# A change to a kernel

A Trainium2 kernel in raw Bass. Each change is traced through the code before it is run; then its result is given, and at the end why.

## The inputs

From the reference program:

~~~python
kernel_name = 'mk_hybrid_d2_jaxref_r8_2f9783'
~~~

The reference program's inputs, by name, type and shape:

~~~text
L0_attn_a_x: float32 [4, 512, 128]
L0_attn_a_w_qkv: float32 [128, 384]
L0_attn_a_w_proj: float32 [128, 128]
L0_attn_a_q_gamma: float32 [8]
L0_attn_a_q_beta: float32 [8]
L0_attn_a_k_gamma: float32 [8]
L0_attn_a_k_beta: float32 [8]
L0_attn_b_W_dq: float32 [128, 32]
L0_attn_b_W_uq: float32 [32, 128]
L0_attn_b_W_dkv: float32 [128, 32]
L0_attn_b_W_uk: float32 [32, 128]
L0_attn_b_W_uv: float32 [32, 128]
L0_attn_b_W_o: float32 [128, 128]
L0_ffn_Wqkv: float32 [6, 128, 3072]
L0_ffn_q_scale: float32 [6, 64]
L0_ffn_k_scale: float32 [6, 64]
L0_ffn_Wo: float32 [6, 1024, 128]
L0_ffn_ln_g: float32 [6, 128]
L0_ffn_ln_b: float32 [6, 128]
L0_ffn_W1: float32 [6, 128, 682]
L0_ffn_b1: float32 [6, 682]
L0_ffn_W2: float32 [6, 341, 128]
L0_ffn_b2: float32 [6, 128]
L1_attn_a_w_qkv: float32 [128, 384]
L1_attn_a_proj_matrix: float32 [16, 8, 32]
L1_attn_a_w_out: float32 [128, 128]
L1_attn_a_b_out: float32 [128]
L1_attn_b_w_qkv: float32 [3, 16, 8, 128]
L1_attn_b_w_o: float32 [128, 128]
L1_ffn_w_gate: int32 [384, 128]
L1_ffn_w_up: int32 [384, 128]
L1_ffn_w_down: int32 [128, 384]
~~~

## The kernel

This version passes the check below. Parts that the changes do not touch are left out, as marked.

~~~python
import numpy as np
from contextlib import ExitStack
import concourse.bass as bass
from concourse import mybir
from concourse.alu_op_type import AluOpType as ALU
F32 = mybir.dt.float32
BF16 = mybir.dt.bfloat16
I32 = mybir.dt.int32
ACT = mybir.ActivationFunctionType
AX = mybir.AxisListType
P = 128
BATCH, SEQ = 4, 512
TOK = BATCH * SEQ
EPS = 1e-5
DEPTH, HEADS, HD, WIN = 6, 16, 64, 32
# ... lines 16 to 18 left out
FF_ROWS = [min(P, FF - P * j) for j in range(3)]
TB = SEQ // P
KEYS = 2 * WIN
NEG = -1e30
SH, SD = 16, 8
SG = SH // 4
# ... lines 25 to 27 left out
        self.sem, self.counted, self.name = sem, counted, name
        self.start = counted.get(name, 0)
    def at(self, n):
        return n + self.start
# ... lines 32 to 36 left out
def constants():
# ... lines 38 to 56 left out
    band = np.concatenate([first] + [later] * 7, 1).astype(np.float32)
# ... lines 58 to 76 left out
        self.ident = sb(ctx, "ident", [P, P])
        self.ident16 = sb(ctx, "ident16", [P, P], BF16)
        self.mean_w = sb(ctx, "mean_w", [P, P])
        self.small = sb(ctx, "small", [P, 8])
        self.ps = ctx.enter_context(nc.psum_tensor("ps", [P, 8, 512], F32))
# ... lines 82 to 93 left out
        at = [start]
# ... lines 95 to 129 left out
def load_and_transpose(core):
    nc, d = core.nc, core.d
    loaded, loaded_id, made, turned, moved = core.events("ld_x", "ld_ident", "consts_made", "x_turned", "x_moved")
    with ExitStack() as ctx:
# ... lines 134 to 136 left out
        def _(sp):
            sp.dma_start(core.ident[:, :], d["identity"]).then_inc(loaded_id.sem, 16)
# ... lines 139 to 146 left out
        def _(pe):
            pe.wait_ge(loaded_id.sem, 16)
            pe.wait_ge(loaded.sem, 16)
            for k in range(TOK // P):
                bank = k // 4 % 4
                last = pe.transpose(core.ps[:, bank, k % 4 * P:k % 4 * P + P], xt[:, k, :], core.ident[:, :])
# ... lines 153 to 155 left out
        def _(dve):
            dve.wait_ge(loaded_id.sem, 16)
            dve.tensor_copy(core.ident16[:, :], core.ident[:, :])
# ... lines 159 to 166 left out
WINDOWS = SEQ // WIN
# ... lines 168 to 170 left out
def local_block(core, attention):
    nc, d, x, z, ps = core.nc, core.d, core.x, core.z, core.ps
    ev = core.events
    pj_ready, tq_ready, tk_ready, s_ready, vp_ready, av_ready = ev(
        "pj_ready", "tq_ready", "tk_ready", "s_ready", "vp_ready", "av_ready")
    zt_ready, mean_ready, var_ready, gate_ready, value_ready, w2_ready = ev(
        "zt_ready", "mean_ready", "var_ready", "gate_ready", "value_ready", "w2_ready")
    sq_done, q_kept, ln_done, inv_done, exp_done, v_kept, band_set = ev("sq_done", "q_kept", "ln_done", "inv_done", "exp_done", "v_kept", "band_set")
    z_kept, fsq_done, fln_done, frs_done, gate_kept, gelu_done = ev("z_kept", "fsq_done", "fln_done", "frs_done", "gate_kept", "gelu_done")
    rope_done, ss_done, ssc_done, k_kept, max_done, den_done, recip_done, pturned = ev(
        "rope_done", "ss_done", "ssc_done", "k_kept", "max_done", "den_done", "recip_done", "pturned")
    tables_done, z_attn, fc_done, bias_mm, bias_done, fh_done, fm_done, z_ffn = ev(
        "tables_done", "z_attn", "fc_done", "bias_mm", "bias_done", "fh_done", "fm_done", "z_ffn")
    sum_done, qkr_done, pn_done, xs_done, fs_done, cleared = ev("sum_done", "qkr_done", "pn_done", "xs_done", "fs_done", "cleared")
    l_mean, l_centred, l_squared, l_var, l_ln, l_rstd, l_z = ev("n_mean", "n_centred", "n_squared", "n_var", "n_ln", "n_rstd", "n_done")
    ld_tables, ld_ffc, *ld_w = ev(
        "ld_tables", "ld_ffc", "ld_wq_even", "ld_wq_odd", "ld_wvo_even", "ld_wvo_odd", "ld_ff_even", "ld_ff_odd")
# ... lines 188 to 194 stand in the diff
        return m if 0 <= m < STEPS else None
    def row_of(turn):
        return slice(turn % BATCH * SEQ, turn % BATCH * SEQ + SEQ)
    def ff_turn(k, at):
        turn, s = divmod(k - at, STEPS_A_TURN)
        return turn - 1 if s == 0 and 0 <= turn - 1 < TURNS else None
    early, late = core.region(*EARLY), core.region(*LATE)
    wq0, wvo0 = early("wq", [P, 2 * INNER]), early("wvo", [P, 4, 4 * P])
# ... lines 203 to 207 left out
    bandf = early("bandf", [P, 2, TB * KEYS])
    band = early("band", [P, TB * KEYS], BF16)
    wq1, wvo1 = early("wq", [P, 2 * INNER]), early("wvo", [P, 4, 4 * P])
    rope1 = early("rope", [P, 2, TB, 2 * HD])
    wq, wvo, rope = (wq0, wq1), (wvo0, wvo1), (rope0, rope1)
    ra = late("ra", [P, 2, 2, 512])
    rb = late("rb", [P, 2, 512])
    qkr = late("qkr", [P, 2, 2, 512])
    kt = late("kt", [P, 8, WIN + SEQ])
# ... lines 217 to 221 left out
    ssq = late("ssq", [P, 2, 16])
    inv = late("inv", [P, 2, 16])
    qt = late("qt", [P, 2, 4 * TB, WIN])
    pr = late("pr", [P, 2, 8, KEYS])
    neg = late("neg", [P, 2, 8])
    den = late("den", [P, 2, 8])
    rden = late("rden", [P, 2, 8])
    pn = late("pn", [P, 2, 8, KEYS])
# ... lines 230 to 239 left out
        return next((b for b, at in LN_AT.items() if at == k - lag), None)
# ... lines 241 to 246 left out
    def sync(sp):
# ... lines 248 to 254 left out
        def load_wvo(l):
            sp.dma_start(wvo[l % 2][:, :, :], core.wvo[l].rearrange("p (j c) -> p j c", j=4)).then_inc(ld_wvo[l % 2].sem, 16)
        for k in range(-PRE, N_STEPS):
            if k == -PRE:
# ... lines 259 to 268 left out
                sp.dma_start(bandf[:, :, :], d["band"].rearrange("p (v c) -> p v c", v=2)).then_inc(ld_tables.sem, 16)
# ... lines 270 to 293 left out
    def gpsimd(pool):
# ... lines 295 to 299 left out
        for k in range(-PRE, N_STEPS):
# ... lines 301 to 308 left out
            if k == 0:
                attention.all_free(pool)
                pool.memset(kt[:, :, 0:WIN], 0.0).then_inc(cleared.sem, 1)
# ... lines 312 to 325 left out
            if m is not None:
# ... lines 327 to 330 left out
                pool.tensor_tensor(qkr[:, m % 2, :, :].rearrange("p s (h c) -> p (s h) c", c=HD),
                                   ra[:, m % 2, :, :].rearrange("p s (h c) -> p (s h) c", c=HD),
                                   inv[:, m % 2, :, None].to_broadcast([P, 16, HD]), ALU.mult).then_inc(qkr_done.sem, 1)
            turn, s = divmod(k, STEPS_A_TURN)
            if s == 2 and 2 <= turn + 1 < TURNS:
# ... lines 336 to 341 left out
                pool.wait_ge(qkr_done.sem, qkr_done.at(k - LAG_TR + 1))
# ... lines 343 to 345 left out
            if m is not None:
# ... lines 347 to 349 left out
                pool.tensor_tensor(pn[:, m % 2, :, :], pr[:, m % 2, :, :], rden[:, m % 2, :, None].to_broadcast([P, 8, KEYS]), ALU.mult).then_inc(pn_done.sem, 1)
            yield
    def tensor(pe):
# ... lines 353 to 362 left out
        def gate(a, j):
            l = a // BATCH
            at = FF + FF_AT[j]
            pe.matmul(FB[0:FF_ROWS[j], :], w1[:, l % 2, at:at + FF_ROWS[j]], fh[:, :], start=True, stop=True).then_inc(gate_ready.sem, 1)
        def value(a, j):
            l = a // BATCH
            at = FF_AT[j]
            pe.matmul(FB[0:FF_ROWS[j], :], w1[:, l % 2, at:at + FF_ROWS[j]], fh[:, :], start=True, stop=True).then_inc(value_ready.sem, 1)
        for k in range(-PRE, N_STEPS):
# ... lines 372 to 389 left out
            m = item(k, 0)
            if m is not None:
                turn, s = divmod(m, STEPS_A_TURN)
                l = turn // BATCH
                t, up = divmod(s, 2)
# ... lines 395 to 400 left out
                for qk in range(2):
                    at = qk * INNER + up * 512
                    last = pe.matmul(PJ[:, qk, :], xs[:, turn % 2, t * P:t * P + P], wq[l % 2][:, at:at + 512], start=True, stop=True)
                last.then_inc(pj_ready.sem, 1)
            if (a := ff_turn(k, 10)) is not None:
                pe.wait_ge(fm_done.sem, fm_done.at(3 * a + 2))
                value(a, 2)
            m = item(k, LAG_S)
            if m is not None:
# ... lines 410 to 429 stand in the diff
                pe.matmul(FB, core.mean_w[:, :], fq[:, :], start=True, stop=True).then_inc(var_ready.sem, 1)
            m = item(k, 0)
            if m is not None:
                values(2 * m)
# ... lines 434 to 439 stand in the diff
                t, up = divmod(s, 2)
                pe.wait_ge(pturned.sem, pturned.at(m + 1))
                pe.wait_ge(v_kept.sem, v_kept.at(turn * WINDOWS + 4 * t + 4))
                if s == 0 and turn:
                    pe.wait_ge(z_kept.sem, z_kept.at(turn))
                for i in range(2):
                    for half in (1, 0):
                        for w in range(TB):
# ... lines 448 to 450 left out
                            last = pe.matmul(PO[32 * w:32 * w + 32, t * P:t * P + P], pt[:, m % 2, i * TB + w, half, :], vs[:, v, 2 * up + i, :],
                                             start=up == 0 and i == 0 and half == 1, stop=up == 1 and i == 1 and half == 0, skip_group_check=True)
# ... lines 453 to 459 left out
            if (a := ff_turn(k, 11)) is not None:
                pe.wait_ge(fm_done.sem, fm_done.at(3 * a + 3))
                for j in range(3):
                    last = pe.matmul(FB, w2[0:FF_ROWS[j], a // BATCH % 2, j, :], fm[0:FF_ROWS[j], j, :], start=j == 0, stop=j == 2)
# ... lines 464 to 477 stand in the diff
                values(2 * m + 1)
            if (a := ff_turn(k, 3)) is not None:
                pe.wait_ge(z_kept.sem, z_kept.at(a + 1))
                if a:
# ... lines 482 to 484 left out
                for t in range(TB):
                    last = pe.transpose(FB[:, t * P:t * P + P], zt[:, t * P:t * P + P], core.ident[:, :])
                last.then_inc(zt_ready.sem, 1)
            if (a := ff_turn(k, 6)) is not None:
                if a % BATCH == 0:
# ... lines 490 to 493 left out
                    for half in range(2):
                        for j in range(3):
                            at = half * FF + FF_AT[j]
                            last = pe.matmul(FB[0:FF_ROWS[j], 3 * half + j:3 * half + j + 1], w1[:, l % 2, at:at + FF_ROWS[j]], ffc[:, 1, l:l + 1], start=True, stop=True, skip_group_check=True)
# ... lines 498 to 502 left out
    def scalar(act):
        def keep_values(n):
            turn, v = divmod(n, WINDOWS)
# ... lines 506 to 509 left out
            act.activation(vs[:, v, :, :].rearrange("p u c -> p (u c)"), VP, ACT.Copy).then_inc(v_kept.sem, 1)
        def keep_gate(a, j):
            rows = FF_ROWS[j]
# ... lines 513 to 515 left out
            act.activation(graw[0:rows, j, :], FB[0:rows, :], ACT.Identity, bias=ffb[0:rows, l % 2, 1, j:j + 1]).then_inc(gate_kept.sem, 1)
        for k in range(-PRE, N_STEPS):
# ... lines 518 to 520 left out
            if (b := ln_batch(k, 1)) is not None:
                act.wait_ge(l_var.sem, l_var.at(b + 1))
                act.activation(ln_tiles(b)[2], ln_bank(b), ACT.Ln, bias=core.small[:, EPS_COL:EPS_COL + 1]).then_inc(l_ln.sem, 1)
                act.wait_ge(l_ln.sem, l_ln.at(b + 1))
                act.activation(ln_tiles(b)[2], ln_tiles(b)[2], ACT.Exp, scale=-0.5).then_inc(l_rstd.sem, 1)
            if k == 0:
                attention.all_free(act)
            m = item(k, 0)
            if m is not None:
                act.wait_ge(pj_ready.sem, pj_ready.at(m + 1))
                if m:
                    act.wait_ge(ss_done.sem, ss_done.at(m))
                act.activation(sq[:, :, :], PJ, ACT.Square).then_inc(sq_done.sem, 1)
            if (a := ff_turn(k, 6)) is not None:
                act.wait_ge(var_ready.sem, var_ready.at(a + 1))
                act.activation(fq[:, :], FB, ACT.Ln, bias=core.small[:, EPS_COL:EPS_COL + 1]).then_inc(fln_done.sem, 1)
                act.wait_ge(fln_done.sem, fln_done.at(a + 1))
                act.activation(fq[:, :], fq[:, :], ACT.Exp, scale=-0.5).then_inc(frs_done.sem, 1)
# ... lines 539 to 544 left out
                act.preload_act_table_set("natural_log_exp_and_others")
            if m is not None:
                keep_values(2 * m)
            if (a := ff_turn(k, 3)) is not None:
                act.wait_ge(av_ready.sem, av_ready.at((a + 1) * STEPS_A_TURN))
# ... lines 550 to 572 stand in the diff
                if m >= 2:
                    act.wait_ge(qkr_done.sem, qkr_done.at(m - 1))
                act.activation(inv[:, m % 2, :], ssq[:, m % 2, :], ACT.Ln, scale=NORM_SCALE).then_inc(ln_done.sem, 1)
                keep_values(2 * m + 1)
            if (a := ff_turn(k, 8)) is not None:
# ... lines 578 to 583 left out
            if m is not None:
                act.wait_ge(ln_done.sem, ln_done.at(m + 1))
                act.activation(inv[:, m % 2, :], inv[:, m % 2, :], ACT.Exp, scale=-0.5, bias=core.small[:, LN_UP_COL:LN_UP_COL + 1]).then_inc(inv_done.sem, 1)
# ... lines 587 to 589 left out
    def vector(dve):
        def tables(l):
            for kind in range(2):
                dve.tensor_tensor(rope[l % 2][:, kind, :, :], base[:, kind, :, :],
                                  scales[:, l, kind, :, :, :].rearrange("p s e c -> p (s e c)")[:, None, :].to_broadcast([P, TB, 2 * HD]), ALU.mult).then_inc(tables_done.sem, 1)
        def product(a, j):
            rows, l = FF_ROWS[j], a // BATCH
            dve.wait_ge(value_ready.sem, value_ready.at(3 * a + j + 1))
            dve.wait_ge(gelu_done.sem, gelu_done.at(a + 1))
            dve.scalar_tensor_tensor(fm[0:rows, j, :], FB[0:rows, :], ffb[0:rows, l % 2, 0, j:j + 1], gl[0:rows, j, :], ALU.add, ALU.mult).then_inc(fm_done.sem, 1)
        for k in range(-PRE, N_STEPS):
# ... lines 601 to 610 left out
            if k == -6:
                dve.wait_ge(ld_tables.sem, ld_tables.at(16 * 11))
                dve.tensor_copy(band[:, :], bandf[:, 0, :]).then_inc(tables_done.sem, 1)
                tables(0)
            if k == 0:
                attention.all_free(dve)
# ... lines 617 to 623 stand in the diff
                if m >= 2:
                    dve.wait_ge(pn_done.sem, pn_done.at(m - 1))
                dve.reciprocal(rden[:, m % 2, :], den[:, m % 2, :]).then_inc(recip_done.sem, 1)
            m = item(k, 0)
            if m is not None:
                turn, s = divmod(m, STEPS_A_TURN)
# ... lines 630 to 635 left out
                if m >= 2:
                    dve.wait_ge(qkr_done.sem, qkr_done.at(m - 1))
                both = PJ.rearrange("p s (h c) -> p s h c", c=HD)
                table = rope[l % 2][:, 0, t, :].rearrange("p (s c) -> p s c", s=2)[:, :, None, :].to_broadcast([P, 2, 8, HD])
                dve.tensor_tensor(ra[:, m % 2, :, :].rearrange("p s (h c) -> p s h c", c=HD), both, table, ALU.mult)
                halves = PJ.rearrange("p s (h e c) -> p s h e c", h=8, e=2)[:, :, :, ::-1, :]
                tableh = rope[l % 2][:, 1, t, :].rearrange("p (s e c) -> p s e c", s=2, e=2)[:, :, None, :, :].to_broadcast([P, 2, 8, 2, HD // 2])
                dve.tensor_tensor(rb[:, :, :].rearrange("p s (h e c) -> p s h e c", h=8, e=2), halves, tableh, ALU.mult).then_inc(rope_done.sem, 1)
            if (a := ff_turn(k, 5)) is not None:
                dve.wait_ge(mean_ready.sem, mean_ready.at(a + 1))
                dve.tensor_tensor(fc[:, :], fs[:, :], FB, ALU.subtract).then_inc(fc_done.sem, 1)
            if (a := ff_turn(k, 6)) is not None:
# ... lines 648 to 652 left out
                if a % BATCH == 0:
                    dve.wait_ge(bias_mm.sem, bias_mm.at(l + 1))
                    sums = FB[:, 0:6].rearrange("p (s j) -> p s j", s=2)
# ... lines 656 to 658 left out
            if (a := ff_turn(k, 11)) is not None:
                l = a // BATCH
                dve.wait_ge(w2_ready.sem, w2_ready.at(a + 1))
                dve.scalar_tensor_tensor(z[:, row_of(a)], FB, ffc[:, 2, l:l + 1], z[:, row_of(a)], ALU.add, ALU.add).then_inc(z_ffn.sem, 1)
            if m is not None:
                if m >= 2:
                    dve.wait_ge(ln_done.sem, ln_done.at(m - 1))
                dve.tensor_reduce(ssq[:, m % 2, :], sq[:, :, :].rearrange("p s (h c) -> p (s h) c", c=HD), AX.X, ALU.add).then_inc(ss_done.sem, 1)
# ... lines 667 to 684 stand in the diff
                dve.tensor_reduce(den[:, m % 2, :], pr[:, m % 2, :, :], AX.X, ALU.add).then_inc(den_done.sem, 1)
            m = item(k, LAG_PN)
            if m is not None:
                dve.wait_ge(pn_done.sem, pn_done.at(m + 1))
# ... lines 689 to 693 left out
            turn, s = divmod(k, STEPS_A_TURN)
# ... lines 695 to 697 left out
    for e in (pj_ready, tq_ready, tk_ready, s_ready, av_ready, sq_done, q_kept, ln_done, inv_done, exp_done,
              rope_done, ss_done, ssc_done, k_kept, max_done, den_done, recip_done, pturned, sum_done, qkr_done, pn_done):
# ... lines 700 to 702 left out
    band_set.leave(STEPS - 1)
# ... lines 704 to 720 left out
    def early_free(eng):
        eng.wait_ge(vp_ready.sem, vp_ready.at(TURNS * WINDOWS))
        eng.wait_ge(rope_done.sem, rope_done.at(STEPS))
        eng.wait_ge(ss_done.sem, ss_done.at(STEPS))
        eng.wait_ge(band_set.sem, band_set.at(STEPS - 1))
# ... lines 726 to 740 left out
def load_output_weights(core, sp, wp, w, sem):
    rows = w.rearrange("(g j c) m -> j g c m", g=SG, j=4)
    for j in range(4):
        sp.dma_start(wp[32 * j:32 * j + 32, :], rows[j]).then_inc(sem, 16)
# ... lines 745 to 750 left out
def small_attention(core, kind, local=None, linear=None, source=None):
    nc, d, x, z, ps = core.nc, core.d, core.x, core.z, core.ps
# ... lines 753 to 780 left out
    squared, row_ln, row_rstd, latent_kept, q_kept, k_kept, qk_squared, qk_ln, qk_rstd = ev(
        "n_squared", "n_ln", "n_rstd", "sa_latent_kept", "sa_q_kept", "sa_k_kept", "sa_qk_squared", "sa_qk_ln", "sa_qk_rstd")
    exp_done, out_kept = ev("sa_exp_done", "sa_out_kept")
    x_summed, centred, row_done, v_kept, max_done, max_kept, mcut_done, out_normed, added = ev(
# ... lines 785 to 787 left out
    vw_mm, vw_kept_act, vw_kept_dve = ev("vw_mm", "vw_kept_act", "vw_kept_dve")
# ... lines 789 to 791 left out
    SLOT = PARTS * SD
    STACK_AT = (7, 9, 11)
    pieces = nc.dram_tensor(f"{kind}_pieces", (BATCH, PARTS, 2, P, SEQ), BF16, kind="Internal").ap()
    if kind == "norm":
        core.wvo = nc.dram_tensor("wvo_scratch", (DEPTH, P, 4 * 4 * P), F32, kind="Internal").ap()
# ... lines 797 to 837 left out
    ou = (heads_only if kind == "plain" else side)("ou", [P, 2, SEQ])
    qs, ks = (qs0, qs1), (ks0, ks1)
    on = out[:, 0, :]
    turned, compact = (out[:, 1 + i, :].rearrange("p (t c) -> p t c", c=32) for i in range(2))
    if kind == "norm":
        wv = [pt[:, 2 + l, 0:INNER] for l in range(DEPTH)]
        wo = [pt[:, 2 + l, INNER:2 * INNER].rearrange("p (k c) -> p k c", c=P) for l in range(DEPTH)]
        wvo = [pt[:, i, :].rearrange("p (j c) -> p j c", j=4) for i in range(2)]
        wvt = [out[:, 2 * i:2 * i + 2, :].rearrange("p g (k c) -> p (g k) c", c=P) for i in range(2)]
    if kind == "norm":
        tmp = pt[:, 0, 0:4 * P].rearrange("p (s c) -> p s c", s=4)
    else:
        tmp = cut[:, :, :, :].rearrange("p a b c -> p (a b c)").bitcast(F32).rearrange("p (s c) -> p s c", c=P)
    mean = pt[:, 1, 0:2 * SH].rearrange("p (s h) -> p s h", s=2)
    by_channel = lambda a: a.rearrange("p s (c h) -> p s h c", c=SD)
    by_head = lambda a: a.rearrange("p s (h c) -> p s h c", c=SD)
    n_ld = {"norm": 2 + 4 + 4, "latent": 6 + 4, "plain": 3}[kind]
    if kind == "norm":
        with nc.Block() as block:
# ... lines 857 to 862 left out
            def _(sp):
                sp.dma_start(mean8[:, :], d["mean_of_8"]).then_inc(ld_w.sem, 16)
                sp.dma_start(tmp[:, 0:3, :], d[f"{n}_w_qkv"].rearrange("p (s c) -> p s c", s=3)).then_inc(ld_w.sem, 16)
                for col, name in enumerate(("q_gamma", "q_beta", "k_gamma", "k_beta")):
                    by_row = d[f"{n}_{name}"][:, None].to_broadcast([SD, SH])
                    sp.dma_start(gb[:, col:col + 1], by_row, allow_slow_non_contiguous=True).then_inc(ld_w.sem, 16)
                load_output_weights(core, sp, wp, d[f"{n}_w_proj"], ld_w.sem)
                for l in range(DEPTH):
                    sp.dma_start(wv[l], d["L0_ffn_Wqkv"][l, :, 2 * INNER:3 * INNER]).then_inc(ld_vw[l].sem, 16)
                    sp.dma_start(wo[l], d["L0_ffn_Wo"][l].rearrange("(k p) c -> p k c", p=P)).then_inc(ld_vw[l].sem, 16)
            @block.vector
            def _(dve):
                dve.wait_ge(ld_w.sem, ld_w.at(16 * n_ld))
                heads = tmp[:, 0:2, :].rearrange("p s (h c) -> p s h c", c=SD)
                dve.tensor_reduce(mean[:, :, :], heads, AX.X, ALU.add).then_inc(prep_dve.sem, 1)
# ... lines 878 to 880 left out
                dve.tensor_tensor(by_channel(w[:, 0:2, :]), by_head(tmp[:, 0:2, :]),
                                  mean[:, :, :, None].to_broadcast([P, 2, SH, SD]), ALU.subtract).then_inc(prep_dve.sem, 1)
                dve.tensor_copy(w[:, 2, :], tmp[:, 2, :])
                dve.tensor_scalar(gb[:, 0:2], gb[:, 0:2], scale, None, ALU.mult).then_inc(prep_dve.sem, 1)
    def sync(sp):
# ... lines 886 to 888 left out
        def stack(b, s, p, heads, done):
            rows = (qs, ks)[s][b % 2][SLOT * p:SLOT * p + SLOT, heads, :]
            if s == 0:
                of_part = pieces[b, p, 0].rearrange("(c h) t -> c h t", c=SD)[:, heads, :].rearrange("c h t -> c (h t)")
                sp.dma_start(rows, of_part[:, None, :].to_broadcast([SD, PARTS, rows.shape[1] * SEQ])).then_inc(done.sem, 16)
            else:
                all_parts = pieces[b, :, 1].rearrange("e (c h) t -> c e h t", c=SD)[:, :, heads, :].rearrange("c e h t -> c e (h t)")
                sp.dma_start(rows, all_parts).then_inc(done.sem, 16)
# ... lines 897 to 945 left out
    def gpsimd(pool):
        def cut_step(b, step):
            if step == 0:
                if kind == "norm":
                    pool.wait_ge(qk_ready.sem, qk_ready.at(b + 1))
                else:
                    pool.wait_ge(q_kept.sem, q_kept.at(b + 1))
                    pool.wait_ge(k_kept.sem, k_kept.at(b + 1))
# ... lines 954 to 962 left out
        def set_ones(par):
            rows = ks[par][:, :, :].rearrange("r h t -> r (h t)").bitcast(F32)
            pool.memset(rows, TWO_ONES).then_inc(ones_set.sem, 1)
# ... lines 966 to 1016 left out
    def tensor(pe):
# ... lines 1018 to 1025 left out
        def prepare(k):
            if (b := batch_at(k, -10)) is not None:
# ... lines 1028 to 1039 left out
                elif b:
                    pe.wait_ge(k_kept.sem, k_kept.at(b))
# ... lines 1042 to 1054 left out
            else:
# ... lines 1056 to 1058 left out
                if (b := batch_at(k, -6)) is not None:
                    pe.wait_ge(q_kept.sem, q_kept.at(b + 1))
                    pe.matmul(ROW, w[:, 1, :], hb[:, b % 2, :], start=True, stop=True).then_inc(k_mm.sem, 1)
            if (b := batch_at(k, 11)) is not None and b >= 2:
                if kind == "latent" and b + 1 < BATCH:
                    pe.wait_ge(q_kept.sem, q_kept.at(b + 2))
                elif b + 1 < BATCH:
                    pe.wait_ge(k_kept.sem, k_kept.at(b + 2))
                elif kind == "norm":
                    pe.wait_ge(qk_ln.sem, qk_ln.at(2 * b + 2))
                else:
                    pe.wait_ge(k_kept.sem, k_kept.at(b + 1))
                values(b)
            if kind == "latent" and (b := batch_at(k, -3)) is not None:
                pe.wait_ge(q_kept.sem, q_kept.at(b + 1))
# ... lines 1074 to 1085 left out
            if (b := batch_at(k, 0)) is not None and b < 2:
                if kind == "norm":
                    pe.wait_ge(qk_ln.sem, qk_ln.at(2 * b + 2))
                else:
                    pe.wait_ge(k_kept.sem, k_kept.at(b + 1))
                values(b)
        def scores(k, n_):
# ... lines 1093 to 1100 left out
            if i_ >= 3:
                pe.wait_ge(max_done.sem, max_done.at(i_ - 2))
# ... lines 1103 to 1127 left out
        for k in range(FIRST, LAST):
# ... lines 1129 to 1134 left out
            if kind == "plain" and k == FIRST + 5:
                pe.wait_ge(prep_dve.sem, prep_dve.at(3))
                pe.transpose(ROW[:, 0:P], tmp[:, 4, :], core.ident[:, :]).then_inc(prep_pe.sem, 1)
            hs, ht = head_at(k, 0), head_at(k, LAG)
            for n_ in range(NP):
                if hs is not None:
                    scores(hs, n_)
                if n_ == 1 and k % 4 == 0 and 0 <= k // 4 - 1 < ROW_GROUPS:
# ... lines 1143 to 1145 left out
                    pe.wait_ge(max_done.sem, max_done.at(4 * NP * (g + 1)))
                    if (before := group_at(k, 13)) is not None and before % SG == SG - 1:
                        pe.wait_ge(added.sem, added.at(before // SG + 1))
                    pe.matmul(ps[0:4 * TB, MISC_BANK, 0:P], nm[:, g % 2, :, :].rearrange("p h i -> p (h i)"), core.ident[:, :], start=True, stop=True).then_inc(mt_mm.sem, 1)
                if ht is not None:
                    turned_scores(ht, n_)
            for at, blocks in AV_AT.items():
                if (g := group_at(k, 4 + at)) is not None:
# ... lines 1154 to 1160 left out
                    for j in blocks:
                        off, cols = part[j]
                        for hh in range(4):
                            last = pe.matmul(ps[32 * hh:32 * hh + 32, AV_BANK, SEQ - cols:SEQ], va[:, g // SG % 2, j, 4 * (g % SG) + hh, :],
                                             pt[:, (4 * g + hh) % RING, off:off + cols], start=j == 0, stop=j == TB - 1, skip_group_check=True)
# ... lines 1166 to 1174 left out
            if (l := layer_at(k, TURN_VW)) is not None:
                pe.wait_ge(ld_vw[l].sem, ld_vw[l].at(32))
                if l:
                    pe.wait_ge(vw_kept_act.sem, vw_kept_act.at(2 * l - 1))
                    pe.wait_ge(vw_kept_dve.sem, vw_kept_dve.at(2 * l - 1))
                for c in range(8):
                    last = pe.transpose(ps[:, c // 4, c % 4 * P:c % 4 * P + P], wv[l][:, c * P:c * P + P], core.ident[:, :])
                last.then_inc(vw_mm.sem, 1)
            if (l := layer_at(k, MAKE_VW)) is not None:
                pe.wait_ge(vw_kept_act.sem, vw_kept_act.at(2 * l + 1))
                pe.wait_ge(vw_kept_dve.sem, vw_kept_dve.at(2 * l + 1))
                if l:
                    pe.wait_ge(vw_kept_act.sem, vw_kept_act.at(2 * l))
# ... lines 1188 to 1194 stand in the diff
            yield
    def scalar(act):
        ROW = ps[:, ROW_BANK, :]
        def keep_values(b):
            act.wait_ge(v_mm.sem, v_mm.at(b + 1))
            if b == 0:
# ... lines 1201 to 1203 left out
            act.activation(va[:, b % 2, :, :, 0:SD], ROW.rearrange("p (t h c) -> p t h c", t=TB, h=SH), ACT.Copy).then_inc(v_kept.sem, 1)
        def keep_maxima(g):
# ... lines 1206 to 1208 left out
            act.activation(mf[:, :], ps[0:4 * TB, MISC_BANK, 0:P], ACT.Copy).then_inc(max_kept.sem, 1)
        def prepare(k):
# ... lines 1211 to 1215 left out
            if (b := batch_at(k, -9)) is not None:
                act.wait_ge(var_mm.sem, var_mm.at(b + 1))
                act.activation(xq[:, 1, :], ROW, ACT.Ln, bias=core.small[:, EPS_COL:EPS_COL + 1]).then_inc(row_ln.sem, 1)
                act.wait_ge(row_ln.sem, row_ln.at(b + 1))
                act.activation(xq[:, 1, :], xq[:, 1, :], ACT.Exp, scale=-0.5).then_inc(row_rstd.sem, 1)
            if kind == "norm":
                if (b := batch_at(k, -7)) is not None:
                    act.wait_ge(q_mm.sem, q_mm.at(b + 1))
                    act.activation(xq[:, 0, :], ROW, ACT.Copy).then_inc(q_kept.sem, 1)
                if (b := batch_at(k, -6)) is not None:
                    act.wait_ge(k_mm.sem, k_mm.at(b + 1))
                    act.activation(xq[:, 1, :], ROW, ACT.Copy).then_inc(k_kept.sem, 1)
                if (b := batch_at(k, -5)) is not None:
                    act.wait_ge(k_kept.sem, k_kept.at(b + 1))
                    act.activation(x1[:, :, :], xq[:, :, :], ACT.Square).then_inc(qk_squared.sem, 1)
                if (b := batch_at(k, -4)) is not None:
                    act.wait_ge(qvar_mm.sem, qvar_mm.at(b + 1))
                    act.activation(xf[:, 0, :], ROW, ACT.Ln, bias=core.small[:, EPS_COL:EPS_COL + 1]).then_inc(qk_ln.sem, 1)
                if (b := batch_at(k, -3)) is not None:
                    act.wait_ge(kvar_mm.sem, kvar_mm.at(b + 1))
                    act.activation(xf[:, 1, :], ROW, ACT.Ln, bias=core.small[:, EPS_COL:EPS_COL + 1]).then_inc(qk_ln.sem, 1)
                    act.wait_ge(qk_ln.sem, qk_ln.at(2 * b + 2))
                    act.activation(xf[:, :, :], xf[:, :, :], ACT.Exp, scale=-0.5).then_inc(qk_rstd.sem, 1)
# ... lines 1239 to 1245 left out
            if kind != "norm":
                if (b := batch_at(k, -5 if kind == "latent" else -7)) is not None:
                    act.wait_ge(q_mm.sem, q_mm.at(b + 1))
                    act.activation(xf[:, 0, :], ROW, ACT.Copy, scale=scale).then_inc(q_kept.sem, 1)
                if (b := batch_at(k, -3 if kind == "latent" else -6)) is not None:
                    act.wait_ge(k_mm.sem, k_mm.at(b + 1))
                    act.activation(xf[:, 1, :], ROW, ACT.Copy).then_inc(k_kept.sem, 1)
        for k in range(FIRST, LAST):
# ... lines 1254 to 1260 left out
            if (g := group_at(k, 8)) is not None:
# ... lines 1262 to 1264 left out
                act.activation(ou[:, g % 2, :], ps[:, AV_BANK, :], ACT.Copy).then_inc(out_kept.sem, 1)
            if (h := head_at(k, LAG)) is not None:
# ... lines 1267 to 1271 left out
                for n_, piece in enumerate(k_pieces):
# ... lines 1273 to 1276 left out
                    act.activation(pt[:, h % RING, col:col + cols], ps[:, K_BANKS[i_ % 2], 0:cols], ACT.Exp).then_inc(exp_done.sem, 1)
# ... lines 1278 to 1285 left out
                keep_values(b)
            if (l := layer_at(k, TURN_VW)) is not None:
                act.wait_ge(vw_mm.sem, vw_mm.at(2 * l + 1))
                act.activation(wvt[l % 2][:, 0:4, :], ps[:, 0, :].rearrange("p (k c) -> p k c", c=P), ACT.Copy).then_inc(vw_kept_act.sem, 1)
            if (l := layer_at(k, MAKE_VW)) is not None:
                act.wait_ge(vw_mm.sem, vw_mm.at(2 * l + 2))
                if l >= 2:
                    act.wait_ge(vw_stored[l % 2].sem, vw_stored[l % 2].at(16 * (l // 2)))
                act.activation(wvo[l % 2][:, 0:2, :], ps[:, 2:4, :], ACT.Copy).then_inc(vw_kept_act.sem, 1)
                act.wait_ge(vw_kept_act.sem, vw_kept_act.at(2 * l + 2))
                act.wait_ge(vw_kept_dve.sem, vw_kept_dve.at(2 * l + 2))
                act.dma_start(core.wvo[l], pt[:, l % 2, :]).then_inc(vw_stored[l % 2].sem, 16)
            yield
    def vector(dve):
        ROW = ps[:, ROW_BANK, :]
        for k in range(FIRST, LAST):
            if kind == "latent" and k == FIRST + 3:
# ... lines 1303 to 1321 left out
            if (h := head_at(k, 0)) is not None:
# ... lines 1323 to 1325 left out
                for n_, piece in enumerate(q_pieces):
                    i_ = NP * h + n_
                    dve.wait_ge(s_mm.sem, s_mm.at(i_ + 1))
                    for i, col in piece:
                        keys = P * (i + 1) if causal else SEQ
                        last = dve.tensor_reduce(nm[:, g % 2, h % 4, i:i + 1], ps[:, Q_BANKS[i_ % 3], col:col + keys], AX.X, ALU.max, negate=True)
                    last.then_inc(max_done.sem, 1)
            if (g := group_at(k, 9)) is not None:
# ... lines 1334 to 1340 left out
                dve.tensor_tensor(compact[:, :, SD * (g % SG):SD * (g % SG) + SD], turned[:, :, 0:SD],
                                  rd[:, :, None].to_broadcast([P, SEQ // 32, SD]), ALU.mult).then_inc(out_normed.sem, 1)
# ... lines 1343 to 1361 left out
            if (l := layer_at(k, TURN_VW)) is not None:
                dve.wait_ge(vw_mm.sem, vw_mm.at(2 * l + 1))
                if l >= 2:
                    dve.wait_ge(vw_mm.sem, vw_mm.at(2 * l - 2))
                dve.tensor_copy(wvt[l % 2][:, 4:8, :], ps[:, 1, :].rearrange("p (k c) -> p k c", c=P)).then_inc(vw_kept_dve.sem, 1)
            if (l := layer_at(k, MAKE_VW)) is not None:
                dve.wait_ge(vw_mm.sem, vw_mm.at(2 * l + 2))
                if l >= 2:
                    dve.wait_ge(vw_stored[l % 2].sem, vw_stored[l % 2].at(16 * (l // 2)))
                dve.tensor_copy(wvo[l % 2][:, 2:4, :], ps[:, 4:6, :]).then_inc(vw_kept_dve.sem, 1)
            yield
    for e in (mean_mm, var_mm, q_mm, k_mm, v_mm, y_mm, squared, row_ln, row_rstd, q_kept, k_kept, centred, row_done, v_kept, added):
        e.leave(BATCH)
    if kind == "norm":
        for e in (qvar_mm, kvar_mm, qk_squared, qk_rstd, qk_normed, qk_ready):
            e.leave(BATCH)
        qk_ln.leave(2 * BATCH)
# ... lines 1379 to 1383 left out
    for e in (s_mm, st_mm, max_done, exp_done):
# ... lines 1385 to 1407 left out
    def row_free(eng):
# ... lines 1409 to 1411 left out
        else:
            eng.wait_ge(k_kept.sem, k_kept.at(BATCH))
# ... lines 1414 to 1421 left out
def linear_attention(core, local):
    nc, d, x, z, ps = core.nc, core.d, core.x, core.z, core.ps
# ... lines 1424 to 1453 left out
    on = out[:, 0, :]
# ... lines 1455 to 1550 left out
    def scalar(act):
        for k in range(LIN_FIRST, LAST):
# ... lines 1553 to 1555 left out
            if (b := batch_at(k, -3)) is not None:
                act.wait_ge(norm_mm.sem, norm_mm.at(2 * b + 2))
                act.activation(rs[:, :], ps[:, VAR_BANK, :], ACT.Ln, bias=core.small[:, EPS_COL:EPS_COL + 1]).then_inc(norm_act.sem, 1)
                act.wait_ge(norm_act.sem, norm_act.at(3 * b + 2))
                act.activation(rs[:, :], rs[:, :], ACT.Exp, scale=-0.5).then_inc(norm_act.sem, 1)
            if (b := batch_at(k, 0)) is not None:
                act.wait_ge(proj_mm.sem, proj_mm.at(b + 1))
                act.activation(qk[:, :, :], ps[:, 0:2, :], ACT.Copy).then_inc(qk_kept.sem, 1)
            b, g = part_at(k, 9, SG)
            if b is not None:
# ... lines 1566 to 1568 left out
                act.activation(ou[:, g % 2, :], ps[:, g % 2, :], ACT.Identity, bias=cols[:, 1:2]).then_inc(out_kept.sem, 1)
# ... lines 1570 to 1577 left out
    def vector(dve):
        for k in range(LIN_FIRST, LAST):
# ... lines 1580 to 1584 left out
            if k == -3:
                dve.wait_ge(ld_w.sem, ld_w.at(96))
                dve.tensor_tensor(feat_w[:, :, :], pm[:, None, :].to_broadcast([P, SH, 32]),
                                  hoc[:, :, None].to_broadcast([P, SH, 32]), ALU.mult).then_inc(prep_dve.sem, 1)
# ... lines 1589 to 1599 left out
            if (b := batch_at(k, 8)) is not None:
                dve.wait_ge(kv_mm.sem, kv_mm.at(b + 1))
                dve.tensor_tensor(kv[:, :, :], ps[:, KV_BANK, :].rearrange("p (g c) -> p g c", g=SG),
                                  own[:, None, :].to_broadcast([P, SG, P]), ALU.mult).then_inc(kv_kept.sem, 1)
# ... lines 1604 to 1608 left out
            if b is not None:
# ... lines 1610 to 1617 left out
                dve.tensor_tensor(compact[:, :, SD * i:SD * i + SD], turned[:, :, 0:SD],
                                  rd[:, :, None].to_broadcast([P, SEQ // 32, SD]), ALU.mult).then_inc(out_normed.sem, 1)
# ... lines 1620 to 1648 left out
def swiglu(core, source, local=None):
    nc, d, x, z, ps = core.nc, core.d, core.x, core.z, core.ps
# ... lines 1651 to 1662 left out
        core.sw = tile("sw", [P, 3, T, P]), tile("sg", [P, T, SEQ]), tile("se", [P, T, SEQ]), tile("sx", [P, SEQ])
# ... lines 1664 to 1745 left out
    def scalar(act):
        for k in range(FIRST, LAST):
# ... lines 1748 to 1750 left out
            if (b := batch_at(k, 1)) is not None:
                act.wait_ge(norm_mm.sem, norm_mm.at(2 * b + 2))
                act.activation(se[:, 1, :], row_bank(b), ACT.Ln, bias=core.small[:, EPS_COL:EPS_COL + 1]).then_inc(norm_act.sem, 1)
                act.wait_ge(norm_act.sem, norm_act.at(3 * b + 2))
                act.activation(se[:, 1, :], se[:, 1, :], ACT.Exp, scale=-0.5).then_inc(norm_act.sem, 1)
                if apart(b):
                    act.preload_act_table(ACT.Silu)
            for j in range(T):
                if (b := batch_at(k, GATE_AT[j])) is not None:
                    act.wait_ge(gate_mm.sem, gate_mm.at(T * b + j + 1))
                    act.activation(sg[:, j, :], gate_bank(b, j), ACT.Silu if apart(b) else ACT.Copy).then_inc(gate_kept.sem, 1)
            if (b := batch_at(k, GATE_AT[-1] + 1)) is not None and not apart(b):
                act.wait_ge(gate_kept.sem, gate_kept.at(T * b + T))
                act.activation(se[:, :, :], sg[:, :, :], ACT.Exp, scale=-1.0).then_inc(silu_done.sem, 1)
                act.wait_ge(silu_done.sem, silu_done.at(T * b + 1))
                act.activation(se[:, :, :], se[:, :, :], ACT.Ln, bias=core.small[:, ONE_COL:ONE_COL + 1]).then_inc(silu_done.sem, 1)
                act.wait_ge(silu_done.sem, silu_done.at(T * b + 2))
                act.activation(se[:, :, :], se[:, :, :], ACT.Exp, scale=-1.0).then_inc(silu_done.sem, 1)
            if not first and (b := batch_at(k, TURN_AT)) is not None:
                act.wait_ge(x_turned.sem, x_turned.at(b + 1))
                act.activation(z[:, cols_of(b)], row_bank(b), ACT.Copy).then_inc(x_moved.sem, 1)
# ... lines 1772 to 1838 left out
        core = Core(nc, ctx, d)
# ... lines 1840 to 1867 left out
~~~

## The check

Each version is built for the chip and then run in the instruction-level simulator with its race detector on. The run must end, and the outputs must be finite and agree with the reference within bounds. A version can fail by a data race, a semaphore race, a deadlock, NaN or inf, wrong values, a read of memory that it has not written, or a refusal by the build. The simulator fills memory that was never written with NaN and refuses most reads of bytes that still belong to an earlier tile.

## Change 1, to the kernel above

~~~diff
--- before.py
+++ after.py
@@ -188,7 +188,7 @@
     ld_wq, ld_wvo, ld_ff = ld_w[0:2], ld_w[2:4], ld_w[4:6]
     LAG_TR, LAG_S, LAG_PN, LAG_AV = 1, 2, 3, 4
     N_STEPS = STEPS + 12
-    PJ, TQ, TK, SB, VP, PO, FB = ps[:, 0:2, :], ps[:, 2, :], ps[:, 3, :], ps[:, 4, :], ps[:, 5, :], ps[:, 6, :], ps[:, 7, :]
+    PJ, TURN, SB, VP, PO, FB = ps[:, 0:2, :], ps[:, 2, :], ps[:, 3:5, 0:TB * KEYS], ps[:, 5, :], ps[:, 6, :], ps[:, 7, :]
     FF_LOADS_A_LAYER = 3
     def item(k, lag):
         m = k - lag
@@ -410,20 +410,18 @@
                 t, up = divmod(m % STEPS_A_TURN, 2)
                 if m == 0:
                     pe.wait_ge(tables_done.sem, tables_done.at(1))
-                    pe.matmul(SB.rearrange("p (i c) -> p i c", i=2), core.ident16[:, :], band[:, None, :].to_broadcast([P, 2, TB * KEYS]),
-                              start=True, stop=False, skip_group_check=True)
+                    for e in range(2):
+                        pe.matmul(SB[:, e, :], core.ident16[:, :], band[:, :], start=True, stop=False, skip_group_check=True)
                 else:
                     pe.wait_ge(band_set.sem, band_set.at(m))
                 pe.wait_ge(q_kept.sem, q_kept.at(m + 1))
                 pe.wait_ge(k_kept.sem, k_kept.at(m + 1))
-                for i in range(2):
-                    for w in range(TB):
-                        for j in range(4):
-                            p, e = divmod(j, 2)
+                for w in range(TB):
+                    for pair in range(4):
+                        for e in range(2):
                             rows = slice(64 * e, 64 * e + 64)
-                            at = (i * TB + w) * KEYS
-                            last = pe.matmul(SB[32 * j:32 * j + 32, at:at + KEYS], qt[rows, m % 2, (2 * i + p) * TB + w, :],
-                                             kt[rows, 4 * up + 2 * i + p, t * P + w * WIN:t * P + w * WIN + KEYS], start=False, stop=i == 1 and w == TB - 1, skip_group_check=True)
+                            last = pe.matmul(SB[32 * pair:32 * pair + 32, e, w * KEYS:w * KEYS + KEYS], qt[rows, m % 2, pair * TB + w, :],
+                                             kt[rows, 4 * up + pair, t * P + w * WIN:t * P + w * WIN + KEYS], start=False, stop=w == TB - 1, skip_group_check=True)
                 last.then_inc(s_ready.sem, 1)
             if (a := ff_turn(k, 6)) is not None:
                 pe.wait_ge(fsq_done.sem, fsq_done.at(a + 1))
@@ -434,6 +432,13 @@
             if (a := ff_turn(k, 5)) is not None:
                 pe.wait_ge(fs_done.sem, fs_done.at(a + 1))
                 pe.matmul(FB, core.mean_w[:, :], fs[:, :], start=True, stop=True).then_inc(mean_ready.sem, 1)
+            m = item(k, LAG_TR)
+            if m is not None:
+                pe.wait_ge(qkr_done.sem, qkr_done.at(m + 1))
+                pe.wait_ge(k_kept.sem, k_kept.at(m))
+                for j in range(4):
+                    last = pe.transpose(TURN[:, j * P:j * P + P], qkr[:, m % 2, 0, j * P:j * P + P], core.ident[:, :])
+                last.then_inc(tq_ready.sem, 1)
             m = item(k, LAG_AV)
             if m is not None:
                 turn, s = divmod(m, STEPS_A_TURN)
@@ -464,14 +469,9 @@
                 last.then_inc(w2_ready.sem, 1)
             m = item(k, LAG_TR)
             if m is not None:
-                pe.wait_ge(qkr_done.sem, qkr_done.at(m + 1))
-                pe.wait_ge(q_kept.sem, q_kept.at(m))
+                pe.wait_ge(q_kept.sem, q_kept.at(m + 1))
                 for j in range(4):
-                    last = pe.transpose(TQ[:, j * P:j * P + P], qkr[:, m % 2, 0, j * P:j * P + P], core.ident[:, :])
-                last.then_inc(tq_ready.sem, 1)
-                pe.wait_ge(k_kept.sem, k_kept.at(m))
-                for j in range(4):
-                    last = pe.transpose(TK[:, j * P:j * P + P], qkr[:, m % 2, 1, j * P:j * P + P], core.ident[:, :])
+                    last = pe.transpose(TURN[:, j * P:j * P + P], qkr[:, m % 2, 1, j * P:j * P + P], core.ident[:, :])
                 last.then_inc(tk_ready.sem, 1)
             m = item(k, 0)
             if m is not None:
@@ -550,23 +550,23 @@
                 if a:
                     act.wait_ge(zt_ready.sem, zt_ready.at(a))
                 act.activation(zt[:, :], PO, ACT.Copy).then_inc(z_kept.sem, 1)
+            m = item(k, LAG_TR)
+            if m is not None:
+                act.wait_ge(tq_ready.sem, tq_ready.at(m + 1))
+                act.activation(qt[:, m % 2, :, :].rearrange("p w c -> p (w c)"), TURN, ACT.Copy).then_inc(q_kept.sem, 1)
             m = item(k, LAG_S)
             if m is not None:
                 act.wait_ge(max_done.sem, max_done.at(m + 1))
                 if m >= 2:
                     act.wait_ge(pn_done.sem, pn_done.at(m - 1))
                 for n in range(8):
-                    last = act.activation(pr[:, m % 2, n, :], SB[:, n * KEYS:n * KEYS + KEYS], ACT.Exp, bias=neg[:, m % 2, n:n + 1])
+                    last = act.activation(pr[:, m % 2, n, :], SB[:, n // TB, n % TB * KEYS:n % TB * KEYS + KEYS], ACT.Exp, bias=neg[:, m % 2, n:n + 1])
                 last.then_inc(exp_done.sem, 1)
             before = m
-            m = item(k, LAG_TR)
-            if m is not None:
-                act.wait_ge(tq_ready.sem, tq_ready.at(m + 1))
-                act.activation(qt[:, m % 2, :, :].rearrange("p w c -> p (w c)"), TQ, ACT.Copy).then_inc(q_kept.sem, 1)
             if before is not None and before + 1 < STEPS:
                 kind = 0 if (before + 1) % STEPS_A_TURN < 2 else 1
                 act.wait_ge(exp_done.sem, exp_done.at(before + 1))
-                act.activation(SB.rearrange("p (i c) -> p i c", i=2), bandf[:, kind, None, :].to_broadcast([P, 2, TB * KEYS]), ACT.Copy).then_inc(band_set.sem, 1)
+                act.activation(SB, bandf[:, kind, None, :].to_broadcast([P, 2, TB * KEYS]), ACT.Copy).then_inc(band_set.sem, 1)
             m = item(k, 0)
             if m is not None:
                 act.wait_ge(ssc_done.sem, ssc_done.at(m + 1))
@@ -617,7 +617,7 @@
             m = item(k, LAG_S)
             if m is not None:
                 dve.wait_ge(s_ready.sem, s_ready.at(m + 1))
-                dve.tensor_reduce(neg[:, m % 2, :], SB.rearrange("p (n c) -> p n c", c=KEYS), AX.X, ALU.max, negate=True).then_inc(max_done.sem, 1)
+                dve.tensor_reduce(neg[:, m % 2, :].rearrange("p (e w) -> p e w", e=2), SB.rearrange("p e (w c) -> p e w c", c=KEYS), AX.X, ALU.max, negate=True).then_inc(max_done.sem, 1)
             m = item(k, LAG_PN)
             if m is not None:
                 dve.wait_ge(den_done.sem, den_done.at(m + 1))
@@ -667,18 +667,18 @@
             if (a := ff_turn(k, 9)) is not None:
                 product(a, 0)
                 product(a, 1)
+            m = item(k, 0)
+            if m is not None:
+                dve.wait_ge(ss_done.sem, ss_done.at(m + 1))
+                dve.tensor_scalar(ssq[:, m % 2, :], ssq[:, m % 2, :], 1e-24, None, ALU.max).then_inc(ssc_done.sem, 1)
             m = item(k, LAG_TR)
             if m is not None:
                 dve.wait_ge(tk_ready.sem, tk_ready.at(m + 1))
                 t, up = divmod(m % STEPS_A_TURN, 2)
-                dve.tensor_copy(kt[:, 4 * up:4 * up + 4, WIN + t * P:WIN + t * P + P], TK.rearrange("p (k c) -> p k c", k=4)).then_inc(k_kept.sem, 1)
+                dve.tensor_copy(kt[:, 4 * up:4 * up + 4, WIN + t * P:WIN + t * P + P], TURN.rearrange("p (k c) -> p k c", k=4)).then_inc(k_kept.sem, 1)
             if (a := ff_turn(k, 3)) is not None:
                 dve.wait_ge(zt_ready.sem, zt_ready.at(a + 1))
                 dve.tensor_tensor(z[:, row_of(a)], z[:, row_of(a)], FB, ALU.add).then_inc(z_attn.sem, 1)
-            m = item(k, 0)
-            if m is not None:
-                dve.wait_ge(ss_done.sem, ss_done.at(m + 1))
-                dve.tensor_scalar(ssq[:, m % 2, :], ssq[:, m % 2, :], 1e-24, None, ALU.max).then_inc(ssc_done.sem, 1)
             m = item(k, LAG_S)
             if m is not None:
                 dve.wait_ge(exp_done.sem, exp_done.at(m + 1))
@@ -1188,7 +1188,7 @@
                     pe.wait_ge(vw_kept_dve.sem, vw_kept_dve.at(2 * l))
                 for c in range(8):
                     for e in range(2):
-                        u, j = divmod(2 * c + e, 4)
+                        u, j = 2 * (c // 4) + e, c % 4
                         rows = slice(64 * e, 64 * e + 64)
                         last = pe.matmul(ps[:, 2 + j, u * P:u * P + P], wvt[l % 2][rows, c, :], wo[l][rows, c, :], start=True, stop=True)
                 last.then_inc(vw_mm.sem, 1)
~~~

### Trace

1. Hunks in order.
   - Names: `TQ`, `TK` become `TURN` (bank 2). `SB` becomes banks 3 and 4, columns 0:256 each (`TB * KEYS` = 4·64).
   - PE scores: two band matmuls; head pair chooses the quadrant, `e` the bank.
   - PE: the q transpose moves ahead of AV, with a wait on `k_kept`.
   - PE: the k transpose goes into `TURN` after `q_kept.at(m + 1)`.
   - ACT: the q copy moves ahead of exp; exp and band writes use the new `SB`.
   - DVE: the maximum reads 4-D `SB`; the ssq clamp moves ahead of the k copy, which reads `TURN`.
   - Norm attention, `MAKE_VW`: the `u, j` mapping for banks 2..5.

2. Does the head order still agree between probabilities and values? Head = 8·up + 2·pair + e. Scores put it at partitions `32 * pair`, slot n = 4e + w. AV contracts `pt[:, m % 2, i * TB + w, half, :]` with `vs[:, v, 2 * up + i, :]`, so u = 2·up + e and partition block j = pair. For `wv` chunk c = 4·up + pair, the new line `u, j = 2 * (c // 4) + e, c % 4` gives the same. Example: up=1, pair=2, e=1 is head 13, c=6, u=3, j=2 on both sides. Values agree.

3. Is `TURN` protected? For m=0: q transpose after `qkr_done.at(1)` and `k_kept.at(0)`, ACT copies after `tq_ready.at(1)`, k transpose after `q_kept.at(1)`, DVE copies after `tk_ready.at(1)`. For m=1 the q transpose waits `k_kept.at(1)`. Middle m=20 needs `k_kept.at(20)`, then `q_kept.at(21)`. The last m=STEPS-1 follows the same alternation. Each reader is finished before the next write to bank 2. Closed by the two PE waits.

4. Can the new order make a cycle? Take step k=11, where `ff_turn(k, 3)` is turn 0. ACT waits `av_ready.at(8)` before its q copy. PE runs scores item 9, the q transpose of item 10, then AV item 7, the eighth AV, and only then the k transpose that waits for q. AV needs `pturned.at(8)`; its producer lines are left out, but the DVE block for `LAG_PN` handles item 7 at step 10. ACT can therefore leave its wait and supply q. At `ff_turn(k, 6)` PE's variance matmul and ACT's Ln both stand before the moved pair. At `ff_turn(k, 11)` the w2 matmul stands before the k transpose, and the DVE wait on `w2_ready` before the k copy. No printed cycle.

5. Does exp after the q copy starve anything? Exp for item k-2 waits `max_done`, which DVE produces early in step k from scores that PE issued before the q transpose. The q transpose waits `qkr_done.at(k)`, which Pool's multiply raises in its step k from products of step k-1, and the previous k copy, from step k-1. The DVE `den` reduction waits for exp after its k copy; the k copy needs only the earlier ACT q copy. This closes too. The clamp waits `ss_done.at(m + 1)`, emitted just above it on DVE, and ACT's Ln still waits `ssc_done`.

6. Is the score accumulation seeded correctly? At m=0 each of banks 3 and 4 gets `start=True` over all 128 partitions and columns 0:256, setting the bits there. Score matmuls use `start=False`. For m ≥ 1 ACT rewrites the band after `exp_done.at(before + 1)`, and PE waits `band_set.at(m)`. The Trainium skill's PSUM page says ACT writes leave the bits alone, so scores accumulate onto the band. No printed local matmul clears banks 3 or 4 afterwards: PJ is 0:2, TURN 2, VP 5, PO 6, FB 7. The bank choice behind `ln_bank` is left out, as are later consumers' free waits.

7. Are operands legal? Band matmuls write 256 fp32, 1024 bytes of one bank. The DVE input is `[P,2,4,64]` with output `[P,2,4]`; `neg` index 4e+w matches ACT's `n // TB, n % TB`. The ACT broadcast `[P,2,256]` matches `SB`. ACT reads and writes PSUM in fp32. Counts per item stay one for `q_kept`, `k_kept`, `tq_ready`, `tk_ready`, with STEPS-1 for `band_set`. Closed.

8. Do concurrent score row tiles share a bank × quadrant? `rows` 0:64 (`e=0`) always write bank 3, `rows` 64:128 always bank 4. For pair=0, w=0 both target quadrant 0, but in different banks. For the last pair=3, w=3 likewise. Closed by `SB[32 * pair:32 * pair + 32, e, ...]`.

9. The same question for `MAKE_VW`. Operands are `wvt[l % 2][rows, c, :]` and `wo[l][rows, c, :]` with `rows = slice(64 * e, 64 * e + 64)`: K=64, row tile 0 or 64, output on all four quadrants, 128 fp32 columns. Before, j = (2c+e) % 4:
   - c=0: e=0 bank 2, e=1 bank 3.
   - c=1: banks 4 and 5.
   - c=2: banks 2 and 3 again.
   - c=7: banks 4 and 5.

   The parity of j equalled e, so each bank only saw one row tile.

10. After the change j = c % 4 has no e in it:
   - c=0: e=0 writes `ps[:, 2, 0:128]` from rows 0:64, and the next instruction, e=1, writes `ps[:, 2, 128:256]` from rows 64:128.
   - c=4: bank 2, columns 256:384 and 384:512, again both tiles.
   - c=7: bank 5 from both tiles.

   Nothing waits between them; the only increment is `last.then_inc(vw_mm.sem, 1)` after all sixteen.

11. Does PE queue order save this? The Trainium skill's PSUM page says different row tiles cannot access one bank at the same time, that software must keep them apart, and that two such writes into one bank × quadrant raise `PSUM_COLLISION` at 4 or more columns. The tensor engine page gives overlapping matmuls for different row groups, about 4 ns apart, even though they complete in program order. Byte ranges are disjoint, but the collision rule is by bank and quadrant, not address. The suspicion stands for every c in every layer.

12. Weighing. The local block's new sharing closes by its waits, and the head mapping is consistent. The remaining fault is the pair of row tiles meeting in each of banks 2 to 5 during `MAKE_VW`. It comes before the weights of the local block are used. It depends on the check enforcing row-tile conflicts within PE; if only ordering across engines and overlapping bytes count, the version would pass, since the numbers agree. The printed facts favour a PSUM bank conflict, with substantial doubt.

Verdict before the run: it fails with a data race (chance of passing: 46 in 100).

### Result

The version failed with a data race.

~~~text
PsumBankConflict: PSUM bank conflict (core 0): PE WRITE(ps) and the earlier PE WRITE(ps) both use PSUM bank 2, partitions 0-31, and nothing orders them: the earlier instruction is PE instruction #27 and engine PE is only synchronized with PE instructions through #26. PSUM collision: two Tensor Engine matmuls from different row tiles (stationary operands at SBUF partitions 0 and 64, tiling mode 64x128) write the same PSUM bank quadrant (partitions 0-127 and 0-127) without ordering. The PE array runs different row tiles of one tiling mode concurrently; on trn2 this is NRT error 1004 (PSUM_COLLISION) at 4 or more fp32 columns per matmul and silently wrong sums at 1-2 columns.
Prior Instruction I-5651 :  PE Matmult wait:S[vw_kept_dve]>=1 out=[dt.float32@ps_set+1024:[[4096, 128], [1, 128]]] in=[dt.float32@pt_25_124_set+5120:[[16384, 64], [1, 128]], dt.float32@out_26_125_set:[[2048, 64], [1, 128]]] start_tensor_calc=True stop_tensor_calc=True tile_size=(64, 128) tile_position=(0, 0) 
Current Instruction I-5652 :  PE Matmult out=[dt.float32@ps_set+1152:[[4096, 128], [1, 128]]] in=[dt.float32@pt_25_124_set+1053696:[[16384, 64], [1, 128]], dt.float32@out_26_125_set+131072:[[2048, 64], [1, 128]]] start_tensor_calc=True stop_tensor_calc=True tile_size=(64, 128) tile_position=(64, 0) 
~~~

## Trying a fix

Step 10 found it: I-5651 and I-5652 are c=0, e=0 and e=1, tile positions (0, 0) and (64, 0), both in bank 2. Each bank needs one row tile. Banking by `u` supplies that and keeps the new `wvo` order if both evacuations permute.

~~~diff
--- before.py
+++ after.py
@@ -1191,5 +1191,5 @@
                         u, j = 2 * (c // 4) + e, c % 4
                         rows = slice(64 * e, 64 * e + 64)
-                        last = pe.matmul(ps[:, 2 + j, u * P:u * P + P], wvt[l % 2][rows, c, :], wo[l][rows, c, :], start=True, stop=True)
+                        last = pe.matmul(ps[:, 2 + u, j * P:j * P + P], wvt[l % 2][rows, c, :], wo[l][rows, c, :], start=True, stop=True)
                 last.then_inc(vw_mm.sem, 1)
             yield
@@ -1292,5 +1292,6 @@
                 if l >= 2:
                     act.wait_ge(vw_stored[l % 2].sem, vw_stored[l % 2].at(16 * (l // 2)))
-                act.activation(wvo[l % 2][:, 0:2, :], ps[:, 2:4, :], ACT.Copy).then_inc(vw_kept_act.sem, 1)
+                act.activation(wvo[l % 2][:, :, 0:2 * P].rearrange("p j (u c) -> p u j c", u=2),
+                               ps[:, 2:4, :].rearrange("p u (j c) -> p u j c", j=4), ACT.Copy).then_inc(vw_kept_act.sem, 1)
                 act.wait_ge(vw_kept_act.sem, vw_kept_act.at(2 * l + 2))
                 act.wait_ge(vw_kept_dve.sem, vw_kept_dve.at(2 * l + 2))
@@ -1369,5 +1370,6 @@
                 if l >= 2:
                     dve.wait_ge(vw_stored[l % 2].sem, vw_stored[l % 2].at(16 * (l // 2)))
-                dve.tensor_copy(wvo[l % 2][:, 2:4, :], ps[:, 4:6, :]).then_inc(vw_kept_dve.sem, 1)
+                dve.tensor_copy(wvo[l % 2][:, :, 2 * P:4 * P].rearrange("p j (u c) -> p u j c", u=2),
+                                ps[:, 4:6, :].rearrange("p u (j c) -> p u j c", j=4)).then_inc(vw_kept_dve.sem, 1)
             yield
     for e in (mean_mm, var_mm, q_mm, k_mm, v_mm, y_mm, squared, row_ln, row_rstd, q_kept, k_kept, centred, row_done, v_kept, added):
~~~

Since u has the parity of e, banks 2 and 4 see only rows 0:64 and banks 3 and 5 only rows 64:128. ACT and DVE still read separate banks, their strided writes are disjoint, and the DMA waits for both, so counts and values stay. The risks are the four-dimensional patterns, a coarse overlap test, and left-out waits of a later phase on bank 3, whose last reader is now the exp. These leave moderate doubt. Chance of passing: 79 in 100.

The patched version passed the check.

The run confirms that banking by `u`, with both evacuations permuted, passes the conflict check and keeps the outputs within bounds; the patched version was not run on a chip. This cures the fault: each bank again has one row tile, with no added wait. One row tile for each bank is not the only cure, as the try's "needs" suggests: the rule forbids only unordered writes, so a wait between the two tiles' writes to a bank would keep it too. The change's order of heads, `TURN` and two-bank `SB` all stay, and the printed code shows no other place to mend.

## Why change 1 failed

The deciding rule is in the Trainium skill's PSUM page: different row tiles of one tiling mode must not write one bank and quadrant unordered, even at disjoint columns. Before the change `divmod(2 * c + e, 4)` gave j the parity of e, which kept the row tiles in separate banks. A chip would be harmed: at 128 fp32 columns per matmul the page gives error 1004.

The trace in hindsight. The forecast was right. Steps 9 to 11 decided it, and they hold: the old bank parity, the collapse to `j = c % 4`, and queue order failing to protect two row tiles.

Step 4 noted that the producer of `pturned` is left out, and step 6 the lines behind `ln_bank` and the later waits. The result settles step 12's doubt: the checker does enforce conflicts between two PE writes. The patched version keeps the `TURN` and two-bank `SB` hunks, so the cycle, seeding and head-order doubts are settled for the simulator only.

To carry over. When a change remaps the PSUM placement of matmuls that use different row tiles, here operands that start at partitions 0 and 64, tabulate the bank and quadrant per row tile: unordered writes from two row tiles of one tiling mode must not share a bank and quadrant, even at disjoint columns.
